# Semaphore thresholds of the recurrent scan, the fallback scan and the second-stage group pipeline: zero-valued waits removed, first group peeled

A Trainium2 kernel in raw Bass, reviewed for correctness before it was run.

## The reference

~~~python
import numpy as np
import jax
import jax.numpy as jnp
def _softmax(x, axis=-1):
    return jax.nn.softmax(x, axis=axis)
def _gelu(x):
    return jax.nn.gelu(x, approximate=True)
def _silu(x):
    return jax.nn.silu(x)
def _sigmoid(x):
    return jax.nn.sigmoid(x)
def _layernorm(x, axis=-1, eps=1e-05):
    m = jnp.mean(x, axis=axis, keepdims=True)
    v = jnp.var(x, axis=axis, keepdims=True)
    return (x - m) / jnp.sqrt(v + eps)
def _scatter_add(tgt, idx, src, axis=0):
    return tgt.at[idx].add(src)
def _segment_sum(src, seg, n):
    return jax.ops.segment_sum(src, seg, n)
kernel_name = 'mk_audio_tower_d1_tok_audfeat512_r4_f529a3'
def setup_inputs(seed: int=0):
    np.random.seed(seed)
    _w = jnp.asarray
    def _rec_inputs():
        import jax
        import jax.numpy as jnp
        _rk = jax.random.key(seed)
        x = -3.53888e-05 + 1.00021 * jax.random.normal(jax.random.fold_in(_rk, 1), (8, 750, 23), jnp.float32)
        return x
    x = _rec_inputs()
    def _L0_tok_setup():
        import jax, jax.numpy as jnp
        import numpy as np
        CONTEXT = 5
        DILATION = 1
        BN_EPS = 1e-05
        def _tdnn_forward(x, W, b, gamma, beta):
            B, T, D = x.shape
            L = T - (CONTEXT - 1) * DILATION
            frames = jnp.stack([jax.lax.dynamic_slice_in_dim(x, k * DILATION, L, axis=1) for k in range(CONTEXT)], axis=2)
            patches = frames.reshape(B, L, CONTEXT * D)
            y = jnp.einsum('blf,of->blo', patches, W) + b
            y = jax.nn.relu(y)
            mean = jnp.mean(y, axis=(0, 1))
            var = jnp.var(y, axis=(0, 1))
            y = (y - mean) * jax.lax.rsqrt(var + BN_EPS) * gamma + beta
            return y
        key = jax.random.key(seed)
        k1, k2, k3 = jax.random.split(key, 3)
        B, T, D, O = (64, 1024, 23, 128)
        x = jax.random.normal(k1, (B, T, D), dtype=jnp.float32)
        fan_in = D * CONTEXT
        bound = 1.0 / np.sqrt(fan_in)
        W = jax.random.uniform(k2, (O, fan_in), dtype=jnp.float32, minval=-bound, maxval=bound)
        b = jax.random.uniform(k3, (O,), dtype=jnp.float32, minval=-bound, maxval=bound)
        gamma = jnp.ones((O,), dtype=jnp.float32)
        beta = jnp.zeros((O,), dtype=jnp.float32)
        return {'x': x, 'W': W, 'b': b, 'gamma': gamma, 'beta': beta}
    _L0_tok_all = _L0_tok_setup()
    _L0_tok_in = {k: v for k, v in _L0_tok_all.items() if k in ('W', 'b', 'gamma', 'beta')}
    del _L0_tok_all
    def _L0_attn_setup():
        import jax, jax.numpy as jnp
        import numpy as np
        B, T, I, H, O = (32, 128, 128, 256, 128)
        key = jax.random.key(seed)
        ks = jax.random.split(key, 7)
        s_ih = 1.0 / np.sqrt(H)
        s_lin = 1.0 / np.sqrt(H)
        return {'x': jax.random.normal(ks[0], (B, T, I), dtype=jnp.float32), 'W_ih': jax.random.uniform(ks[1], (H, I), jnp.float32, -s_ih, s_ih), 'W_hh': jax.random.uniform(ks[2], (H, H), jnp.float32, -s_ih, s_ih), 'b_ih': jax.random.uniform(ks[3], (H,), jnp.float32, -s_ih, s_ih), 'b_hh': jax.random.uniform(ks[4], (H,), jnp.float32, -s_ih, s_ih), 'W_out': jax.random.uniform(ks[5], (O, H), jnp.float32, -s_lin, s_lin), 'b_out': jax.random.uniform(ks[6], (O,), jnp.float32, -s_lin, s_lin)}
    _L0_attn_all = _L0_attn_setup()
    _L0_attn_in = {k: v for k, v in _L0_attn_all.items() if k in ('W_ih', 'W_hh', 'b_ih', 'b_hh', 'W_out', 'b_out')}
    del _L0_attn_all
    def _L0_ffn_setup():
        import jax, jax.numpy as jnp
        import numpy as np
        B, T, H = (8, 2048, 128)
        E, R = (4, 16)
        SCALE = 0.04
        key = jax.random.key(seed)
        ks = jax.random.split(key, 7)
        return {'x': jax.random.normal(ks[0], (B, T, H), jnp.float32), 'gate_w': jax.random.normal(ks[1], (E, H), jnp.float32) * SCALE, 'thr_w': jax.random.normal(ks[2], (1, H), jnp.float32) * SCALE, 'fc1_w': jax.random.normal(ks[3], (E, H, H), jnp.float32) * SCALE, 'lora_A': jax.random.normal(ks[4], (E, H, R), jnp.float32) * SCALE, 'lora_B': jax.random.normal(ks[5], (E, R, H), jnp.float32) * SCALE, 'fc2_w': jax.random.normal(ks[6], (E, H, H), jnp.float32) * SCALE}
    _L0_ffn_all = _L0_ffn_setup()
    _L0_ffn_in = {k: v for k, v in _L0_ffn_all.items() if k in ('gate_w', 'thr_w', 'fc1_w', 'lora_A', 'lora_B', 'fc2_w')}
    del _L0_ffn_all
    return {'x': x, 'L0_tok_W': _L0_tok_in['W'], 'L0_tok_b': _L0_tok_in['b'], 'L0_tok_gamma': _L0_tok_in['gamma'], 'L0_tok_beta': _L0_tok_in['beta'], 'L0_attn_W_ih': _L0_attn_in['W_ih'], 'L0_attn_W_hh': _L0_attn_in['W_hh'], 'L0_attn_b_ih': _L0_attn_in['b_ih'], 'L0_attn_b_hh': _L0_attn_in['b_hh'], 'L0_attn_W_out': _L0_attn_in['W_out'], 'L0_attn_b_out': _L0_attn_in['b_out'], 'L0_ffn_gate_w': _L0_ffn_in['gate_w'], 'L0_ffn_thr_w': _L0_ffn_in['thr_w'], 'L0_ffn_fc1_w': _L0_ffn_in['fc1_w'], 'L0_ffn_lora_A': _L0_ffn_in['lora_A'], 'L0_ffn_lora_B': _L0_ffn_in['lora_B'], 'L0_ffn_fc2_w': _L0_ffn_in['fc2_w']}
def reference(x, L0_tok_W, L0_tok_b, L0_tok_gamma, L0_tok_beta, L0_attn_W_ih, L0_attn_W_hh, L0_attn_b_ih, L0_attn_b_hh, L0_attn_W_out, L0_attn_b_out, L0_ffn_gate_w, L0_ffn_thr_w, L0_ffn_fc1_w, L0_ffn_lora_A, L0_ffn_lora_B, L0_ffn_fc2_w):
    import jax
    import jax.numpy as jnp
    def _L0_tok_ref(x, W, b, gamma, beta):
        import jax, jax.numpy as jnp
        import numpy as np
        CONTEXT = 5
        DILATION = 1
        BN_EPS = 1e-05
        def _tdnn_forward(x, W, b, gamma, beta):
            B, T, D = x.shape
            L = T - (CONTEXT - 1) * DILATION
            frames = jnp.stack([jax.lax.dynamic_slice_in_dim(x, k * DILATION, L, axis=1) for k in range(CONTEXT)], axis=2)
            patches = frames.reshape(B, L, CONTEXT * D)
            y = jnp.einsum('blf,of->blo', patches, W) + b
            y = jax.nn.relu(y)
            mean = jnp.mean(y, axis=(0, 1))
            var = jnp.var(y, axis=(0, 1))
            y = (y - mean) * jax.lax.rsqrt(var + BN_EPS) * gamma + beta
            return y
        return _tdnn_forward(x, W, b, gamma, beta)
    def _L0_attn_ref(x, W_ih, W_hh, b_ih, b_hh, W_out, b_out):
        import jax, jax.numpy as jnp
        import numpy as np
        B, T, I, H, O = (32, 128, 128, 256, 128)
        xp = jnp.einsum('bti,hi->bth', x, W_ih) + b_ih + b_hh
        h0 = jnp.zeros((x.shape[0], W_hh.shape[0]), dtype=x.dtype)
        def step(h, xp_t):
            h = jax.nn.relu(xp_t + h @ W_hh.T)
            return (h, h)
        _, hs = jax.lax.scan(step, h0, jnp.swapaxes(xp, 0, 1))
        hs = jnp.swapaxes(hs, 0, 1)
        return jnp.einsum('bth,oh->bto', hs, W_out) + b_out
    def _L0_ffn_ref(x, gate_w, thr_w, fc1_w, lora_A, lora_B, fc2_w):
        import jax, jax.numpy as jnp
        import numpy as np
        B, T, H = (8, 2048, 128)
        E, R = (4, 16)
        SCALE = 0.04
        b, t, h = x.shape
        e = gate_w.shape[0]
        xf = x.reshape(-1, h)
        gate_logits = jax.nn.softmax(xf @ gate_w.T, axis=-1)
        thresholds = jax.nn.sigmoid(xf @ thr_w.T) * (1.0 / e)
        adapted = gate_logits - thresholds
        selected = (adapted >= 0).astype(xf.dtype)
        weights = adapted * selected
        wsum = jnp.sum(weights, axis=-1, keepdims=True)
        wsum = jnp.where(wsum == 0, jnp.ones_like(wsum), wsum)
        weights = weights / wsum
        hidden = jax.nn.relu(jnp.einsum('ni,ehi->neh', xf, fc1_w))
        lo = jnp.einsum('neh,ehr->ner', hidden, lora_A)
        lo = jnp.einsum('ner,ero->neo', lo, lora_B)
        expert_out = jnp.einsum('neo,edo->ned', lo, fc2_w)
        out = jnp.einsum('ne,ned->nd', weights, expert_out)
        return out.reshape(b, t, h)
    h = _L0_tok_ref(x, L0_tok_W, L0_tok_b, L0_tok_gamma, L0_tok_beta)
    h = h + _L0_attn_ref(_layernorm(h, axis=-1), L0_attn_W_ih, L0_attn_W_hh, L0_attn_b_ih, L0_attn_b_hh, L0_attn_W_out, L0_attn_b_out)
    h = h + _L0_ffn_ref(_layernorm(h, axis=-1), L0_ffn_gate_w, L0_ffn_thr_w, L0_ffn_fc1_w, L0_ffn_lora_A, L0_ffn_lora_B, L0_ffn_fc2_w)
    return h
_drawn_inputs = setup_inputs
def setup_inputs(seed=0):
    import zlib
    import numpy as np
    out = dict(_drawn_inputs(seed))
    spreads = {'L0_tok_gamma': (1.0, 0.2), 'L0_tok_beta': (0.0, 0.1)}
    factors = {'L0_attn_b_ih': 4.233,
     'L0_attn_b_hh': 3.959,
     'L0_ffn_gate_w': 8.0,
     'L0_ffn_thr_w': 8.0,
     'L0_ffn_fc1_w': 8.0,
     'L0_ffn_lora_A': 8.0,
     'L0_ffn_lora_B': 8.0,
     'L0_ffn_fc2_w': 8.0}
    for name, (base, spread) in spreads.items():
        noise = np.random.default_rng([zlib.crc32(name.encode()), seed]).standard_normal(out[name].shape)
        drawn = base * np.exp(spread * noise) if base else spread * noise
        out[name] = jnp.asarray(drawn.astype(out[name].dtype))
    for name, factor in factors.items():
        out[name] = (out[name] * factor).astype(out[name].dtype)
    return out
~~~

## The kernel before

This version passed the check below.

Parts that the change does not touch are left out, as marked.

~~~python
from contextlib import ExitStack
import concourse.bass as bass
from concourse import mybir
ALU = mybir.AluOpType
ACT = mybir.ActivationFunctionType
AX_X = mybir.AxisListType.X
F32 = mybir.dt.float32
I32 = mybir.dt.int32
P = 128
EPS = 1e-5
def audio_tower(nc, x, tok_w, tok_b, tok_gamma, tok_beta, w_ih, w_hh, b_ih, b_hh, w_out, b_out,
                gate_w, thr_w, fc1_w, lora_a, lora_b, fc2_w, out):
    B, T, D = x.shape
    FEAT, PATCH = tok_w.shape
    CONTEXT = PATCH // D
    HID = w_hh.shape[0]
    KH = HID // P
    E, R = lora_a.shape[0], lora_a.shape[2]
    L = T - CONTEXT + 1
    CHUNKS = P // B
    G = 4
    STEPS = -(-L // (CHUNKS * G)) * G
    GROUPS = STEPS // G
    WARM = 20
    LAST = L - (CHUNKS - 1) * STEPS
    W = G * P
    XW = (G + CONTEXT - 1) * D
    ER = 32
    FULL = LAST // G
    CUT = LAST % G
    TOL = 2.0 ** -20
    assert KH == 2 and FEAT == P and E * ER == P and GROUPS % 2 == 0 and WARM % G == 0
    assert FULL % 2 == 0 and 0 < CUT < G and LAST > 0 and WARM // G == GROUPS // 2 - 1
    COLS = (CHUNKS - 1) * B
    with ExitStack() as ctx:
        def sb(name, shape, dt=F32):
            return ctx.enter_context(nc.sbuf_tensor(name, shape, dt))
        def sem(name):
            return ctx.enter_context(nc.semaphore(name))
# ... lines 40 to 60 left out
        adapt = sb("adapt", [P, P])
        x_sb = sb("x_sb", [P, (STEPS + CONTEXT - 1) * D])
        x_piece = sb("x_piece", [P, 2, XW])
        patch_t = sb("patch_t", [PATCH, 2, W])
# ... lines 65 to 77 left out
        a_in = sb("a_in", [P, GROUPS * W])
        state = sb("state", [P, KH, STEPS + 1, P])
        h_feat = sb("h_feat", [P, W])
        z_feat = sb("z_feat", [P, W])
# ... lines 82 to 99 left out
        cmp_col = sb("cmp_col", [P, 4])
        ok_row = sb("ok_row", [1, P])
        ok_f = sb("ok_f", [1, 1])
        ok_i = sb("ok_i", [1, 1], I32)
        bank = [ctx.enter_context(nc.psum_tensor(f"bank{i}", [P, W], F32)) for i in range(8)]
        names = """ident_zero ident_made x_landed x_landed2 w_landed rnn_landed ffn_landed zeroed x_zeroed
            prep_done prep_copied adapt_done
            piece_ready patch_done patch_copied y_done y_ready bn_stats_done bn_step bn_pool
            hb_ready h_done h_kept ln_mv_ready ln_step z_ready z_done a_ready
            pre0 pre1 state0 state1
            diff_done diff_turned cmp_step cmp_turned ok_ready
            redo_pre redo_state redo_carry
            wout_done hf_ready h2_done h2_ready h2_stats mv2_ready ln2_step z2_ready z2_done zf_ready
            gate_sum gate_done logit_ready logit_turned gate_step exp_ready w_ready w_turned wf_ready
            fc1_done hidden_act hidden_dve low_done low_ready mix_done out_ready stored"""
        S = {n: sem(n) for n in names.split()}
        def wait_apart(eng, name, value):
            eng.wait_ge(S[name], value)
            eng.nop(nofuse=True)
        rb = [[bank[0], bank[1]], [bank[2], bank[3]]]
        block = ctx.enter_context(nc.Block())
        prep = [
            [(tokw_raw[:, :], P, PATCH), (vec_raw[:, :], 8, P)],
            [(wih_raw[:, m, :], P, P) for m in range(KH)],
            [(whh_raw[:, m, k * P:(k + 1) * P], P, P) for m in range(KH) for k in range(KH)],
            [(wout_raw[:, k * P:(k + 1) * P], P, P) for k in range(KH)]
            + [(gate_raw[:, :], ER, P), (lorab_raw[:, :], E * R, P)],
            [(fc1_raw[:, e, :], P, P) for e in range(E)],
            [(fc2_raw[:, e, :], P, P) for e in range(E)],
        ]
        PREP_LOADS = [("w_landed", 7), ("rnn_landed", 2), ("rnn_landed", 2), ("ffn_landed", 7),
                      ("ffn_landed", 7), ("ffn_landed", 7)]
        N_PREP = len(prep)
        @block.sync
        def _(sp):
            rows = STEPS + CONTEXT - 1
            early = (2 * G + CONTEXT - 1) * D
            def x_rows(a, b):
                sp.dma_start(x_sb[0:COLS, a:b], bass.AP(tensor=x.tensor, offset=a,
                             ap=[[STEPS * D, CHUNKS - 1], [T * D, B], [1, b - a]]))\
                    .then_inc(S["x_landed" if a == 0 else "x_landed2"], 16)
            x_rows(0, early)
            sp.dma_start(tokw_raw[:, :], tok_w).then_inc(S["w_landed"], 16)
# ... lines 143 to 145 left out
            sp.dma_start(x_sb[COLS:P, 0:(LAST + CONTEXT - 1) * D],
                         bass.AP(tensor=x.tensor, offset=(CHUNKS - 1) * STEPS * D,
                                 ap=[[T * D, B], [1, (LAST + CONTEXT - 1) * D]])).then_inc(S["x_landed"], 16)
            x_rows(early, rows * D)
# ... lines 150 to 154 left out
            def store(c0, n_chunks, g, steps):
                sp.dma_start(
                    bass.AP(tensor=out.tensor, offset=(c0 * STEPS + G * g) * P,
                            ap=[[STEPS * P, n_chunks], [L * P, B], [1, steps * P]]),
                    o_sb[c0 * B:(c0 + n_chunks) * B, 0:steps * P]).then_inc(S["stored"], 16)
            with sp.Fori(0, FULL) as g:
                sp.wait_ge(S["out_ready"], g + 1)
                store(0, CHUNKS, g, G)
            sp.wait_ge(S["out_ready"], FULL + 1)
            store(0, CHUNKS - 1, FULL, G)
            store(CHUNKS - 1, 1, FULL, CUT)
            with sp.Fori(FULL + 1, GROUPS) as g:
                sp.wait_ge(S["out_ready"], g + 1)
                store(0, CHUNKS - 1, g, G)
            sp.wait_ge(S["stored"], 16 * (GROUPS + 1))
        @block.gpsimd
        def _(pool):
            nc.gpsimd.memset(ident[:, :], 0.0).then_inc(S["ident_zero"], 1)
            pool.wait_ge(S["ident_zero"], 1)
            nc.gpsimd.affine_select(out=ident[:, :], in_=ident[:, :], compare_op=ALU.not_equal, fill=1.0,
                                    base=0, pattern=[[-1, P]], channel_multiplier=1).then_inc(S["ident_made"], 1)
            nc.gpsimd.memset(half_neg[:, :], -0.5)
            pool.wait_ge(S["x_landed"], 32)
            def piece(g, half):
                nc.gpsimd.tensor_copy(x_piece[:, half, :], x_sb[:, bass.ds(g * (G * D), XW)])\
                    .then_inc(S["piece_ready"], 1)
            piece(0, 0)
            piece(1, 1)
            pool.wait_ge(S["x_landed2"], 16)
            with pool.Fori(1, GROUPS // 2) as p:
                for half in range(2):
                    pool.wait_ge(S["patch_done"], 2 * p + (half - 1))
                    piece(2 * p + half, half)
            pool.wait_ge(S["bn_step"], 1)
            nc.gpsimd.tensor_scalar(bn_tmp[:, 0:1], bn_mv[:, 1:2], EPS, None, ALU.add).then_inc(S["bn_pool"], 1)
            pool.wait_ge(S["bn_pool"], 1)
            nc.gpsimd.tensor_tensor(bn_tmp[:, 1:2], bn_tmp[:, 0:1], half_neg[:, 0:1], ALU.pow)\
                .then_inc(S["bn_pool"], 1)
            with pool.Fori(0, GROUPS // 2) as q:
                gp = (q + GROUPS // 4) % (GROUPS // 2)
                for half in range(2):
                    wait_apart(pool, "ln_mv_ready", 2 * q + half + 1)
                    nc.gpsimd.tensor_scalar(ln_ve[:, half, :], ln_mv[:, half, :, 1], EPS, None, ALU.add)\
                        .then_inc(S["ln_step"], 1)
                    pool.wait_ge(S["ln_step"], 4 * q + 2 * half + 1)
                    nc.gpsimd.tensor_tensor(ln_rs[:, half, :], ln_ve[:, half, :], half_neg[:, :], ALU.pow)\
                        .then_inc(S["ln_step"], 1)
            with pool.Fori(0, GROUPS) as g:
                wait_apart(pool, "mv2_ready", g + 1)
                nc.gpsimd.tensor_scalar(ln_ve[:, 0, :], ln_mv[:, 0, :, 1], EPS, None, ALU.add)\
                    .then_inc(S["ln2_step"], 1)
                pool.wait_ge(S["ln2_step"], 2 * g + 1)
                nc.gpsimd.tensor_tensor(ln_rs[:, 0, :], ln_ve[:, 0, :], half_neg[:, :], ALU.pow)\
                    .then_inc(S["ln2_step"], 1)
                pool.wait_ge(S["gate_step"], 10 * g + 10)
                wait_apart(pool, "w_turned", g)
                for j in range(G):
                    last = nc.gpsimd.tensor_scalar(
                        w_wide[:, j, :, :], g_wr[:, j, :].unsqueeze(2).to_broadcast([P, E, ER]),
                        g_ws[:, j:j + 1], None, ALU.mult)
                last.then_inc(S["w_ready"], 1)
        @block.scalar
        def _(act):
            for r, v in ((4, b_ih), (6, b_hh)):
                act.dma_start(vec_raw[r:r + 2, :], v.rearrange("(m h) -> m h", m=KH))\
                    .then_inc(S["w_landed"], 16)
            act.dma_start(wih_raw[:, :, :], w_ih.rearrange("(m h) i -> h m i", m=KH)).then_inc(S["rnn_landed"], 16)
            act.dma_start(whh_raw[:, :, :], w_hh.rearrange("(m h) i -> h m i", m=KH)).then_inc(S["rnn_landed"], 16)
            act.dma_start(wout_raw[:, :], w_out).then_inc(S["ffn_landed"], 16)
            act.wait_ge(S["zeroed"], 1)
            act.dma_start(gate_raw[0:E, :], gate_w).then_inc(S["ffn_landed"], 16)
            act.dma_start(gate_raw[E:E + 1, :], thr_w).then_inc(S["ffn_landed"], 16)
            def copied(dst, src):
# ... lines 228 to 231 left out
            act.wait_ge(S["prep_copied"], 1)
            with act.Fori(0, GROUPS // 2) as p:
                for half in range(2):
                    act.wait_ge(S["y_done"], 2 * p + half + 1)
                    nc.scalar.activation(y_sb[:, bass.ds((2 * p + half) * W, W)], bank[6 + half][:, :],
                                         ACT.Relu, bias=vecs[:, 0:1]).then_inc(S["y_ready"], 1)
            act.wait_ge(S["prep_done"], 2)
# ... lines 239 to 253 left out
            def bn_apply(g, half):
                nc.scalar.activation(hb[:, half, :], y_sb[:, bass.ds(g * W, W)], ACT.Identity,
                                     bias=bn_ab[:, 2:3], scale=bn_ab[:, 0:1]).then_inc(S["hb_ready"], 1)
            act.wait_ge(S["bn_step"], 4)
# ... lines 258 to 262 left out
            def ln1_b(q, half):
                gp = (q + GROUPS // 4) % (GROUPS // 2)
                act.wait_ge(S["z_done"], 2 * q + half + 1)
                copied(a_in[:, bass.ds((2 * gp + half) * W, W)], bank[6 + half][:, :]).then_inc(S["a_ready"], 1)
            def relu1(n, slot, a, src0, src1):
                act.wait_ge(S["pre1"], n + 1)
                nc.scalar.activation(state[:, 1, slot, a:a + src1], rb[1][src0][:, 0:src1], ACT.Relu,
                                     bias=bias_h[:, 1:2]).then_inc(S["state1"], 1)
            ln1_a(0, 0, False)
            ln1_a(0, 1, False)
            ln1_b(0, 0)
            ln1_b(0, 1)
            with act.Fori(0, WARM // G) as i:
                ln1_a(i + 1, 0, True)
                relu1(G * i, 1, B, 0, COLS)
                ln1_a(i + 1, 1, True)
                relu1(G * i + 1, 0, B, 1, COLS)
                relu1(G * i + 2, 1, B, 0, COLS)
                ln1_b(i + 1, 0)
                relu1(G * i + 3, 0, B, 1, COLS)
                ln1_b(i + 1, 1)
            with act.Fori(0, GROUPS) as g:
                for j in range(G):
                    relu1(WARM + G * g + j, bass.ds(G * g + j + 1, 1), 0, j % 2, P)
            def stage1(g):
                act.wait_ge(S["wout_done"], g + 1)
                act.wait_ge(S["h2_done"], g)
                nc.scalar.activation(h_feat[:, :], bank[0][:, :], ACT.Identity, bias=vecs[:, 3:4])\
                    .then_inc(S["hf_ready"], 1)
            def stage1b(g):
                act.wait_ge(S["z2_done"], g + 1)
                act.wait_ge(S["fc1_done"], E * g)
                copied(z_feat[:, :], bank[2][:, :]).then_inc(S["zf_ready"], 1)
            def stage2(g, more):
                act.wait_ge(S["gate_done"], g + 1)
                copied(logit_f[:, :], bank[3][:, 0:P]).then_inc(S["logit_ready"], 1)
                act.wait_ge(S["fc1_done"], E * g + 1)
                act.wait_ge(S["low_done"], g)
                nc.scalar.activation(hidden[:, 0, :], bank[4][:, :], ACT.Relu).then_inc(S["hidden_act"], 1)
                if more:
                    stage1(g + 1)
                act.wait_ge(S["gate_step"], 10 * g + 3)
                nc.scalar.activation(g_exp[:, :, :], g_in[:, :, :], ACT.Exp).then_inc(S["exp_ready"], 1)
                act.wait_ge(S["fc1_done"], E * g + 3)
                nc.scalar.activation(hidden[:, 2, :], bank[4][:, :], ACT.Relu).then_inc(S["hidden_act"], 1)
                act.wait_ge(S["fc1_done"], E * g + 4)
                nc.scalar.activation(hidden[:, 3, :], bank[5][:, :], ACT.Relu).then_inc(S["hidden_act"], 1)
                act.wait_ge(S["w_turned"], g + 1)
                act.wait_ge(S["low_ready"], g)
                copied(w_feat[:, :], bank[3][:, :]).then_inc(S["wf_ready"], 1)
                if more:
                    stage1b(g + 1)
            stage1(0)
            stage1b(0)
            with act.Fori(0, GROUPS - 1) as g:
                stage2(g, True)
            stage2(GROUPS - 1, False)
        @block.vector
        def _(dve):
            tail_cols = (LAST + CONTEXT - 1) * D
            nc.vector.memset(x_sb[96:P, tail_cols:], 0.0).then_inc(S["x_zeroed"], 1)
            nc.vector.memset(gate_raw[:, :], 0.0)
            nc.vector.memset(lora_a_sb[:, :, :], 0.0)
            nc.vector.memset(state[:, :, 0:2, :], 0.0)
            nc.vector.memset(lorab_t[:, :, :], 0.0).then_inc(S["zeroed"], 1)
            def patch_copy(g, half, again):
                dve.wait_ge(S["patch_done"], g + 1)
                if again:
                    dve.wait_ge(S["y_done"], g - 1)
                nc.vector.tensor_copy(patch_t[:, half, :], bank[4 + half][0:PATCH, :])\
                    .then_inc(S["patch_copied"], 1)
            def stats(g, kind):
                wait_apart(dve, "y_ready", g + 1)
                if kind == "full":
                    nc.vector.bn_stats(bn_st[:, bass.ds(g, 1), :], y_sb[:, bass.ds(g * W, W)])\
                        .then_inc(S["bn_stats_done"], 1)
                elif kind == "short":
                    v = y_sb[:, bass.ds(g * W, W)].rearrange("p (j c) -> p j c", j=G)
                    nc.vector.bn_stats(bn_st[:, bass.ds(g, 1), :], v[:, :, 0:COLS])\
                        .then_inc(S["bn_stats_done"], 1)
                else:
                    v = y_sb[:, g * W:(g + 1) * W].rearrange("p (j c) -> p j c", j=G)
                    nc.vector.bn_stats(bn_st[:, g, :], y_sb[:, g * W:g * W + CUT * P])
# ... lines 346 to 348 left out
            stats(0, "full")
            with dve.Fori(1, FULL // 2) as p:
                patch_copy(2 * p, 0, True)
                stats(2 * p - 1, "full")
                patch_copy(2 * p + 1, 1, True)
                stats(2 * p, "full")
            patch_copy(FULL, 0, True)
            stats(FULL - 1, "full")
            patch_copy(FULL + 1, 1, True)
            stats(FULL, "cut")
            with dve.Fori(FULL // 2 + 1, GROUPS // 2) as p:
                patch_copy(2 * p, 0, True)
                stats(2 * p - 1, "short")
# ... lines 362 to 375 left out
            def ln1_stats(q, half):
                gp = (q + GROUPS // 4) % (GROUPS // 2)
                dve.wait_ge(S["h_done"], 2 * q + half + 1)
                for j in range(G):
                    nc.vector.bn_stats(ln_st[:, half, j, :], bank[4 + half][:, j * P:(j + 1) * P])
                nc.vector.tensor_copy(h_tok[:, bass.ds((2 * gp + half) * W, W)], bank[4 + half][:, :])\
                    .then_inc(S["h_kept"], 1)
                wait_apart(dve, "h_kept", 2 * q + half + 1)
# ... lines 384 to 386 left out
            def ln1_norm(q, half, again):
# ... lines 388 to 391 left out
                for j in range(G):
                    last = nc.vector.tensor_scalar(
                        z_sb[:, half, j * P:(j + 1) * P],
                        h_tok[:, bass.ds((2 * gp + half) * W + j * P, P)],
                        ln_mv[:, half, j, 0:1], ln_rs[:, half, j:j + 1], ALU.subtract, ALU.mult)
                last.then_inc(S["z_ready"], 1)
            def relu0(n, slot, a, parity, cols):
                dve.wait_ge(S["pre0"], n + 1)
                nc.vector.tensor_scalar(state[:, 0, slot, a:a + cols], rb[0][parity][:, 0:cols],
                                        bias_h[:, 0:1], 0.0, ALU.add, ALU.max).then_inc(S["state0"], 1)
            ln1_stats(0, 0)
            ln1_stats(0, 1)
            ln1_norm(0, 0, False)
            ln1_norm(0, 1, False)
            with dve.Fori(0, WARM // G) as i:
                relu0(G * i, 1, B, 0, COLS)
                ln1_stats(i + 1, 0)
                relu0(G * i + 1, 0, B, 1, COLS)
                ln1_stats(i + 1, 1)
                relu0(G * i + 2, 1, B, 0, COLS)
                ln1_norm(i + 1, 0, True)
                relu0(G * i + 3, 0, B, 1, COLS)
                ln1_norm(i + 1, 1, True)
            with dve.Fori(0, GROUPS) as g:
                for j in range(G):
                    relu0(WARM + G * g + j, bass.ds(G * g + j + 1, 1), 0, j % 2, P)
            dve.wait_ge(S["state0"], WARM + STEPS)
            dve.wait_ge(S["state1"], WARM + STEPS)
            nc.vector.tensor_tensor(diff[:, :, 0:COLS], state[:, :, 0, B:P], state[:, :, STEPS, 0:COLS],
                                    ALU.subtract).then_inc(S["diff_done"], 1)
            dve.wait_ge(S["diff_turned"], 1)
            turned = [bank[i][0:COLS, 0:KH * P] for i in (4, 5)]
            nc.vector.tensor_reduce(cmp_col[0:COLS, 0:1], turned[0], AX_X, ALU.max)
            nc.vector.tensor_reduce(cmp_col[0:COLS, 1:2], turned[0], AX_X, ALU.min)
            nc.vector.tensor_reduce(cmp_col[0:COLS, 2:3], turned[1], AX_X, ALU.max).then_inc(S["cmp_step"], 1)
            dve.wait_ge(S["cmp_step"], 1)
            nc.vector.scalar_tensor_tensor(cmp_col[0:COLS, 3:4], cmp_col[0:COLS, 1:2], -1.0,
                                           cmp_col[0:COLS, 0:1], ALU.mult, ALU.max).then_inc(S["cmp_step"], 1)
            dve.wait_ge(S["cmp_step"], 2)
# ... lines 431 to 435 left out
            nc.vector.tensor_copy(ok_i[:, :], ok_f[:, :]).then_inc(S["ok_ready"], 1)
            dve.wait_ge(S["ok_ready"], 1)
            ok = dve.value_load(ok_i[0:1, 0:1], min_val=0, max_val=1)
            with dve.If(ok == 0):
                def redo_step(n, s, col):
                    dve.wait_ge(S["redo_pre"], n + 1)
                    for m in range(KH):
                        last = nc.vector.tensor_scalar(
                            state[:, m, bass.ds(s + 1, 1), bass.ds(col, B)], bank[m][:, 0:B],
                            bias_h[:, m:m + 1], 0.0, ALU.add, ALU.max)
                    last.then_inc(S["redo_state"], 1)
                with dve.Fori(0, CHUNKS - 1) as c:
                    with dve.Fori(0, STEPS) as s:
                        redo_step(c * STEPS + s, s, c * B)
                    dve.wait_ge(S["redo_state"], (c + 1) * STEPS)
                    nc.vector.tensor_copy(state[:, :, 0, bass.ds(c * B + B, B)],
                                          state[:, :, STEPS, bass.ds(c * B, B)]).then_inc(S["redo_carry"], 1)
                with dve.Fori(0, STEPS) as s:
                    redo_step((CHUNKS - 1) * STEPS + s, s, COLS)
            dve.end_ifs()
            def stage1(g):
                dve.wait_ge(S["h2_done"], g + 1)
                nc.vector.tensor_tensor(h_tok[:, bass.ds(g * W, W)], bank[1][:, :],
                                        h_tok[:, bass.ds(g * W, W)], ALU.add).then_inc(S["h2_ready"], 1)
                wait_apart(dve, "h2_ready", g + 1)
                for j in range(G):
                    last = nc.vector.bn_stats(ln_st[:, 0, j, :], h_tok[:, bass.ds(g * W + j * P, P)])
                last.then_inc(S["h2_stats"], 1)
                wait_apart(dve, "h2_stats", g + 1)
                for j in range(G):
                    last = nc.vector.bn_aggr(ln_mv[:, 0, j, :], ln_st[:, 0, j, :])
                last.then_inc(S["mv2_ready"], 1)
            def stage1b(g):
                dve.wait_ge(S["ln2_step"], 2 * g + 2)
                dve.wait_ge(S["z2_done"], g)
                for j in range(G):
                    last = nc.vector.tensor_scalar(
                        z_sb[:, 0, j * P:(j + 1) * P], h_tok[:, bass.ds(g * W + j * P, P)],
                        ln_mv[:, 0, j, 0:1], ln_rs[:, 0, j:j + 1], ALU.subtract, ALU.mult)
                last.then_inc(S["z2_ready"], 1)
            def bc(v, n):
                return v.unsqueeze(2).to_broadcast([P, G, n])
            def gates(g):
                k = 10 * g
                def step(n, instr):
                    instr.then_inc(S["gate_step"], 1)
# ... lines 482 to 498 left out
                step(7, nc.vector.tensor_tensor(g_w[:, :, :], g_p[:, :, :], bc(g_inv[:, 1, :], E), ALU.subtract))
                step(8, nc.vector.tensor_scalar(g_wr[:, :, :], g_w[:, :, :], 0.0, None, ALU.max))
                nc.vector.tensor_reduce(g_sum[:, :], g_wr[:, :, :], AX_X, ALU.add).then_inc(S["gate_sum"], 1)
                dve.wait_ge(S["gate_sum"], 2 * g + 1)
                nc.vector.scalar_tensor_tensor(g_sum1[:, :], g_sum[:, :], 0.0, g_sum[:, :],
                                               ALU.is_equal, ALU.add).then_inc(S["gate_sum"], 1)
                dve.wait_ge(S["gate_sum"], 2 * g + 2)
                nc.vector.reciprocal(g_ws[:, :], g_sum1[:, :]).then_inc(S["gate_step"], 2)
            def stage2(g, more, stores):
                gates(g)
                dve.wait_ge(S["fc1_done"], E * g + 2)
                dve.wait_ge(S["low_done"], g)
                nc.vector.tensor_scalar(hidden[:, 1, :], bank[5][:, :], 0.0, None, ALU.max)\
                    .then_inc(S["hidden_dve"], 1)
                gates_b(g)
                if more:
                    stage1(g + 1)
                    stage1b(g + 1)
                dve.wait_ge(S["wf_ready"], g + 1)
                dve.wait_ge(S["low_done"], g + 1)
                dve.wait_ge(S["mix_done"], g)
                nc.vector.tensor_tensor(low[:, :], bank[6][:, :], w_feat[:, :], ALU.mult).then_inc(S["low_ready"], 1)
                dve.wait_ge(S["mix_done"], g + 1)
                dve.wait_ge(S["stored"], 16 * (g + stores))
                nc.vector.tensor_tensor(o_sb[:, :], bank[7][:, :], h_tok[:, bass.ds(g * W, W)], ALU.add)\
                    .then_inc(S["out_ready"], 1)
            stage1(0)
            stage1b(0)
            with dve.Fori(0, FULL + 1) as g:
                stage2(g, True, 0)
            with dve.Fori(FULL + 1, GROUPS - 1) as g:
                stage2(g, True, 1)
            stage2(GROUPS - 1, False, 1)
        @block.tensor
        def _(pe):
            def turn(b, n):
                name, loads = PREP_LOADS[n]
                pe.wait_ge(S[name], 16 * loads)
                for i, (src, rows, cols) in enumerate(prep[n]):
                    last = nc.tensor.transpose(bank[b][0:cols, i * P:i * P + rows], src, ident[0:rows, 0:rows])
# ... lines 539 to 562 left out
            tdnn(2, 0, True)
            with pe.Fori(2, GROUPS // 2) as p:
                patches(2 * p, 0, True)
                tdnn(2 * p - 1, 1, True)
# ... lines 567 to 591 left out
                    pe.wait_ge(S["a_ready"], 2 * q + half - 1)
                for j in range(G):
                    last = nc.tensor.transpose(bank[6 + half][:, j * P:(j + 1) * P],
                                               z_sb[:, half, j * P:(j + 1) * P], ident[:, :])
                last.then_inc(S["z_done"], 1)
            def project(parity, col, cols):
                for m in range(KH):
                    nc.tensor.matmul(rb[m][parity][:, 0:cols], wih_t[:, m * P:(m + 1) * P],
                                     a_in[:, bass.ds(col, cols)], start=True, stop=False)
            def recur(n, parity, rhs, cols):
                for k in range(KH):
                    pe.wait_ge(S["state0" if k == 0 else "state1"], n)
                    for m in range(KH):
                        mm = nc.tensor.matmul(rb[m][parity][:, 0:cols], whh_t[:, (m * KH + k) * P:(m * KH + k + 1) * P],
                                              rhs(k), start=False, stop=(k == KH - 1))
                        if k == KH - 1:
                            mm.then_inc(S["pre0" if m == 0 else "pre1"], 1)
            ln1_turn(0, 0, False)
            ln1_turn(0, 1, False)
            ln1_back(0, 0, False)
            ln1_back(0, 1, False)
            pe.wait_ge(S["a_ready"], 2)
            WARM_COL = (STEPS - WARM) * P
            project(0, WARM_COL, COLS)
            pe.wait_ge(S["zeroed"], 1)
            with pe.Fori(0, WARM // G - 1) as i:
                for j in range(G):
                    recur(G * i + j, j % 2, lambda k: state[:, k, j % 2, B:P], COLS)
                    if j == G - 1:
                        pe.wait_ge(S["a_ready"], i + 3)
                    project((j + 1) % 2, WARM_COL + (G * i + j + 1) * P, COLS)
                    (ln1_turn if j < 2 else ln1_back)(i + 1, j % 2, True)
            i = WARM // G - 1
            for j in range(G):
                recur(G * i + j, j % 2, lambda k: state[:, k, j % 2, B:P], COLS)
                if j < G - 1:
                    project((j + 1) % 2, WARM_COL + (G * i + j + 1) * P, COLS)
                (ln1_turn if j < 2 else ln1_back)(i + 1, j % 2, True)
            project(0, 0, P)
            def main_steps(g, more):
                for j in range(G):
                    recur(WARM + G * g + j, j % 2, lambda k: state[:, k, bass.ds(G * g + j, 1), :], P)
                    if j < G - 1 or more:
                        if j == G - 1:
                            pe.wait_ge(S["a_ready"], GROUPS)
                        project((j + 1) % 2, (G * g + j + 1) * P, P)
            with pe.Fori(0, GROUPS - 1) as g:
                main_steps(g, True)
            main_steps(GROUPS - 1, False)
            pe.wait_ge(S["diff_done"], 1)
            for k in range(KH):
                nc.tensor.transpose(bank[4][0:COLS, k * P:(k + 1) * P], diff[:, k, 0:COLS], ident[:, :])
                last = nc.tensor.transpose(bank[5][0:COLS, k * P:(k + 1) * P], state[:, k, STEPS, 0:COLS],
                                           ident[:, :])
            last.then_inc(S["diff_turned"], 1)
# ... lines 647 to 651 left out
            with pe.If(ok == 0):
                def redo_step(n, s, col):
                    pe.wait_ge(S["redo_state"], n)
                    for m in range(KH):
                        nc.tensor.matmul(bank[m][:, 0:B], wih_t[:, m * P:(m + 1) * P],
                                         a_in[:, bass.ds(s * P + col, B)], start=True, stop=False)
                        for k in range(KH):
                            last = nc.tensor.matmul(
                                bank[m][:, 0:B], whh_t[:, (m * KH + k) * P:(m * KH + k + 1) * P],
                                state[:, k, bass.ds(s, 1), bass.ds(col, B)], start=False, stop=(k == KH - 1))
                    last.then_inc(S["redo_pre"], 1)
                with pe.Fori(0, CHUNKS - 1) as c:
                    wait_apart(pe, "redo_carry", c)
                    with pe.Fori(0, STEPS) as s:
                        redo_step(c * STEPS + s, s, c * B)
                pe.wait_ge(S["redo_carry"], CHUNKS - 1)
                with pe.Fori(0, STEPS) as s:
                    redo_step((CHUNKS - 1) * STEPS + s, s, COLS)
                pe.wait_ge(S["redo_state"], CHUNKS * STEPS)
            pe.end_ifs()
            def w_out_sum(g):
                pe.wait_ge(S["hf_ready"], g)
                for k in range(KH):
                    mm = nc.tensor.matmul(bank[0][:, :], wout_t[:, k * P:(k + 1) * P],
                                          state[:, k, bass.ds(G * g + 1, G), :], start=(k == 0), stop=(k == KH - 1))
                mm.then_inc(S["wout_done"], 1)
            def turn4(dst, src, wait, value, done):
                pe.wait_ge(S[wait], value)
                for j in range(G):
                    last = nc.tensor.transpose(dst[:, j * P:(j + 1) * P], src(j), ident[:, :])
                last.then_inc(S[done], 1)
            def h_turn(g):
                pe.wait_ge(S["h2_ready"], g)
                turn4(bank[1], lambda j: h_feat[:, j * P:(j + 1) * P], "hf_ready", g + 1, "h2_done")
            def z_turn(g):
                pe.wait_ge(S["zf_ready"], g)
                turn4(bank[2], lambda j: z_sb[:, 0, j * P:(j + 1) * P], "z2_ready", g + 1, "z2_done")
            def fc1(g, e):
                if e == 2:
                    pe.wait_ge(S["hidden_act"], 3 * g + 1)
                elif e == 3:
                    pe.wait_ge(S["hidden_dve"], g + 1)
                elif e == 0:
                    pe.wait_ge(S["hidden_act"], 3 * g)
                nc.tensor.matmul(bank[4 + e % 2][:, :], fc1_t[:, e * P:(e + 1) * P], z_feat[:, :],
                                 start=True, stop=True).then_inc(S["fc1_done"], 1)
            def stage2(g, more):
                pe.wait_ge(S["zf_ready"], g + 1)
                pe.wait_ge(S["wf_ready"], g)
                for j in range(G):
                    last = nc.tensor.matmul(bank[3][ER * j:ER * (j + 1), 0:P], gate_t[:, :],
                                            z_feat[:, j * P:(j + 1) * P], start=True, stop=True)
                last.then_inc(S["gate_done"], 1)
                fc1(g, 0)
                pe.wait_ge(S["logit_ready"], g + 1)
                nc.tensor.transpose(bank[3][:, P:2 * P], logit_f[:, :], ident[:, :]).then_inc(S["logit_turned"], 1)
                fc1(g, 1)
                if more:
                    w_out_sum(g + 1)
                fc1(g, 2)
                if more:
                    h_turn(g + 1)
                fc1(g, 3)
                turn4(bank[3], lambda j: w_wide[:, j, :, :], "w_ready", g + 1, "w_turned")
                pe.wait_ge(S["hidden_act"], 3 * g + 3)
                pe.wait_ge(S["hidden_dve"], g + 1)
                pe.wait_ge(S["low_ready"], g)
                for e in range(E):
                    last = nc.tensor.matmul(bank[6][ER * e:ER * (e + 1), :], lora_a_sb[:, e, :], hidden[:, e, :],
                                            start=True, stop=True)
                last.then_inc(S["low_done"], 1)
                if more:
                    z_turn(g + 1)
                pe.wait_ge(S["low_ready"], g + 1)
                pe.wait_ge(S["out_ready"], g)
                for j in range(G):
                    last = nc.tensor.matmul(bank[7][:, j * P:(j + 1) * P], low[:, j * P:(j + 1) * P], adapt[:, :],
                                            start=True, stop=True)
                last.then_inc(S["mix_done"], 1)
            w_out_sum(0)
            h_turn(0)
            z_turn(0)
            with pe.Fori(0, GROUPS - 1) as g:
                stage2(g, True)
            stage2(GROUPS - 1, False)
_INS = ['x', 'L0_tok_W', 'L0_tok_b', 'L0_tok_gamma', 'L0_tok_beta', 'L0_attn_W_ih', 'L0_attn_W_hh',
        'L0_attn_b_ih', 'L0_attn_b_hh', 'L0_attn_W_out', 'L0_attn_b_out', 'L0_ffn_gate_w', 'L0_ffn_thr_w',
        'L0_ffn_fc1_w', 'L0_ffn_lora_A', 'L0_ffn_lora_B', 'L0_ffn_fc2_w']
def kernel(**inputs):
    import numpy as _np
    import concourse.bacc as _bacc
    from concourse import mybir as _mybir
    from concourse.bass_utils import run_bass_kernel_spmd as _run
    nc = _bacc.Bacc("TRN2", target_bir_lowering=False, num_devices=1)
    arrays, args = {}, []
    for name in _INS:
        a = _np.ascontiguousarray(inputs[name])
        arrays[f"in_{name}_dram"] = a
        args.append(nc.dram_tensor(f"in_{name}_dram", a.shape, _mybir.dt.from_np(a.dtype), kind="ExternalInput").ap())
    B, T, D = inputs['x'].shape
    O, F = inputs['L0_tok_W'].shape
    out = nc.dram_tensor("out_dram", (B, T - F // D + 1, O), _mybir.dt.float32, kind="ExternalOutput").ap()
# ... lines 754 to 757 left out
~~~

## The change

The change removes semaphore waits whose threshold is zero. The initial clear of `state` now counts as the first increment of `state0` and `state1`, so every recurrence step waits for at least one. The sequential fallback scan folds `redo_carry` into `redo_state`, seeded by a fresh clear of the first chunk's initial state. In the second stage, group 0 is taken out of each engine's loop and a helper, `wait_past`, emits no wait when the threshold is the constant zero.

~~~diff
--- before.py
+++ after.py
@@ -107,13 +107,16 @@
             piece_ready patch_done patch_copied y_done y_ready bn_stats_done bn_step bn_pool
             hb_ready h_done h_kept ln_mv_ready ln_step z_ready z_done a_ready
             pre0 pre1 state0 state1
             diff_done diff_turned cmp_step cmp_turned ok_ready
-            redo_pre redo_state redo_carry
+            redo_pre redo_state
             wout_done hf_ready h2_done h2_ready h2_stats mv2_ready ln2_step z2_ready z2_done zf_ready
             gate_sum gate_done logit_ready logit_turned gate_step exp_ready w_ready w_turned wf_ready
             fc1_done hidden_act hidden_dve low_done low_ready mix_done out_ready stored"""
         S = {n: sem(n) for n in names.split()}
+        def wait_past(eng, name, value):
+            if not (isinstance(value, int) and value == 0):
+                eng.wait_ge(S[name], value)
         def wait_apart(eng, name, value):
             eng.wait_ge(S[name], value)
             eng.nop(nofuse=True)
         rb = [[bank[0], bank[1]], [bank[2], bank[3]]]
@@ -198,22 +201,26 @@
                         .then_inc(S["ln_step"], 1)
                     pool.wait_ge(S["ln_step"], 4 * q + 2 * half + 1)
                     nc.gpsimd.tensor_tensor(ln_rs[:, half, :], ln_ve[:, half, :], half_neg[:, :], ALU.pow)\
                         .then_inc(S["ln_step"], 1)
-            with pool.Fori(0, GROUPS) as g:
+            def stage_pool(g):
                 wait_apart(pool, "mv2_ready", g + 1)
                 nc.gpsimd.tensor_scalar(ln_ve[:, 0, :], ln_mv[:, 0, :, 1], EPS, None, ALU.add)\
                     .then_inc(S["ln2_step"], 1)
                 pool.wait_ge(S["ln2_step"], 2 * g + 1)
                 nc.gpsimd.tensor_tensor(ln_rs[:, 0, :], ln_ve[:, 0, :], half_neg[:, :], ALU.pow)\
                     .then_inc(S["ln2_step"], 1)
                 pool.wait_ge(S["gate_step"], 10 * g + 10)
-                wait_apart(pool, "w_turned", g)
+                if not isinstance(g, int):
+                    wait_apart(pool, "w_turned", g)
                 for j in range(G):
                     last = nc.gpsimd.tensor_scalar(
                         w_wide[:, j, :, :], g_wr[:, j, :].unsqueeze(2).to_broadcast([P, E, ER]),
                         g_ws[:, j:j + 1], None, ALU.mult)
                 last.then_inc(S["w_ready"], 1)
+            stage_pool(0)
+            with pool.Fori(1, GROUPS) as g:
+                stage_pool(g)
         @block.scalar
         def _(act):
             for r, v in ((4, b_ih), (6, b_hh)):
                 act.dma_start(vec_raw[r:r + 2, :], v.rearrange("(m h) -> m h", m=KH))\
@@ -285,20 +292,20 @@
                 for j in range(G):
                     relu1(WARM + G * g + j, bass.ds(G * g + j + 1, 1), 0, j % 2, P)
             def stage1(g):
                 act.wait_ge(S["wout_done"], g + 1)
-                act.wait_ge(S["h2_done"], g)
+                wait_past(act, "h2_done", g)
                 nc.scalar.activation(h_feat[:, :], bank[0][:, :], ACT.Identity, bias=vecs[:, 3:4])\
                     .then_inc(S["hf_ready"], 1)
             def stage1b(g):
                 act.wait_ge(S["z2_done"], g + 1)
-                act.wait_ge(S["fc1_done"], E * g)
+                wait_past(act, "fc1_done", E * g)
                 copied(z_feat[:, :], bank[2][:, :]).then_inc(S["zf_ready"], 1)
             def stage2(g, more):
                 act.wait_ge(S["gate_done"], g + 1)
                 copied(logit_f[:, :], bank[3][:, 0:P]).then_inc(S["logit_ready"], 1)
                 act.wait_ge(S["fc1_done"], E * g + 1)
-                act.wait_ge(S["low_done"], g)
+                wait_past(act, "low_done", g)
                 nc.scalar.activation(hidden[:, 0, :], bank[4][:, :], ACT.Relu).then_inc(S["hidden_act"], 1)
                 if more:
                     stage1(g + 1)
                 act.wait_ge(S["gate_step"], 10 * g + 3)
@@ -307,24 +314,26 @@
                 nc.scalar.activation(hidden[:, 2, :], bank[4][:, :], ACT.Relu).then_inc(S["hidden_act"], 1)
                 act.wait_ge(S["fc1_done"], E * g + 4)
                 nc.scalar.activation(hidden[:, 3, :], bank[5][:, :], ACT.Relu).then_inc(S["hidden_act"], 1)
                 act.wait_ge(S["w_turned"], g + 1)
-                act.wait_ge(S["low_ready"], g)
+                wait_past(act, "low_ready", g)
                 copied(w_feat[:, :], bank[3][:, :]).then_inc(S["wf_ready"], 1)
                 if more:
                     stage1b(g + 1)
             stage1(0)
             stage1b(0)
-            with act.Fori(0, GROUPS - 1) as g:
+            stage2(0, True)
+            with act.Fori(1, GROUPS - 1) as g:
                 stage2(g, True)
             stage2(GROUPS - 1, False)
         @block.vector
         def _(dve):
             tail_cols = (LAST + CONTEXT - 1) * D
             nc.vector.memset(x_sb[96:P, tail_cols:], 0.0).then_inc(S["x_zeroed"], 1)
             nc.vector.memset(gate_raw[:, :], 0.0)
             nc.vector.memset(lora_a_sb[:, :, :], 0.0)
-            nc.vector.memset(state[:, :, 0:2, :], 0.0)
+            nc.vector.memset(state[:, 0, 0:2, :], 0.0).then_inc(S["state0"], 1)
+            nc.vector.memset(state[:, 1, 0:2, :], 0.0).then_inc(S["state1"], 1)
             nc.vector.memset(lorab_t[:, :, :], 0.0).then_inc(S["zeroed"], 1)
             def patch_copy(g, half, again):
                 dve.wait_ge(S["patch_done"], g + 1)
                 if again:
@@ -414,10 +423,10 @@
                 ln1_norm(i + 1, 1, True)
             with dve.Fori(0, GROUPS) as g:
                 for j in range(G):
                     relu0(WARM + G * g + j, bass.ds(G * g + j + 1, 1), 0, j % 2, P)
-            dve.wait_ge(S["state0"], WARM + STEPS)
-            dve.wait_ge(S["state1"], WARM + STEPS)
+            dve.wait_ge(S["state0"], WARM + STEPS + 1)
+            dve.wait_ge(S["state1"], WARM + STEPS + 1)
             nc.vector.tensor_tensor(diff[:, :, 0:COLS], state[:, :, 0, B:P], state[:, :, STEPS, 0:COLS],
                                     ALU.subtract).then_inc(S["diff_done"], 1)
             dve.wait_ge(S["diff_turned"], 1)
             turned = [bank[i][0:COLS, 0:KH * P] for i in (4, 5)]
@@ -443,14 +452,15 @@
                         last = nc.vector.tensor_scalar(
                             state[:, m, bass.ds(s + 1, 1), bass.ds(col, B)], bank[m][:, 0:B],
                             bias_h[:, m:m + 1], 0.0, ALU.add, ALU.max)
                     last.then_inc(S["redo_state"], 1)
+                nc.vector.memset(state[:, :, 0, 0:B], 0.0).then_inc(S["redo_state"], 1)
                 with dve.Fori(0, CHUNKS - 1) as c:
                     with dve.Fori(0, STEPS) as s:
                         redo_step(c * STEPS + s, s, c * B)
-                    dve.wait_ge(S["redo_state"], (c + 1) * STEPS)
+                    dve.wait_ge(S["redo_state"], (c + 1) * (STEPS + 1))
                     nc.vector.tensor_copy(state[:, :, 0, bass.ds(c * B + B, B)],
-                                          state[:, :, STEPS, bass.ds(c * B, B)]).then_inc(S["redo_carry"], 1)
+                                          state[:, :, STEPS, bass.ds(c * B, B)]).then_inc(S["redo_state"], 1)
                 with dve.Fori(0, STEPS) as s:
                     redo_step((CHUNKS - 1) * STEPS + s, s, COLS)
             dve.end_ifs()
             def stage1(g):
@@ -466,9 +476,9 @@
                     last = nc.vector.bn_aggr(ln_mv[:, 0, j, :], ln_st[:, 0, j, :])
                 last.then_inc(S["mv2_ready"], 1)
             def stage1b(g):
                 dve.wait_ge(S["ln2_step"], 2 * g + 2)
-                dve.wait_ge(S["z2_done"], g)
+                wait_past(dve, "z2_done", g)
                 for j in range(G):
                     last = nc.vector.tensor_scalar(
                         z_sb[:, 0, j * P:(j + 1) * P], h_tok[:, bass.ds(g * W + j * P, P)],
                         ln_mv[:, 0, j, 0:1], ln_rs[:, 0, j:j + 1], ALU.subtract, ALU.mult)
@@ -506,26 +516,27 @@
                 nc.vector.reciprocal(g_ws[:, :], g_sum1[:, :]).then_inc(S["gate_step"], 2)
             def stage2(g, more, stores):
                 gates(g)
                 dve.wait_ge(S["fc1_done"], E * g + 2)
-                dve.wait_ge(S["low_done"], g)
+                wait_past(dve, "low_done", g)
                 nc.vector.tensor_scalar(hidden[:, 1, :], bank[5][:, :], 0.0, None, ALU.max)\
                     .then_inc(S["hidden_dve"], 1)
                 gates_b(g)
                 if more:
                     stage1(g + 1)
                     stage1b(g + 1)
                 dve.wait_ge(S["wf_ready"], g + 1)
                 dve.wait_ge(S["low_done"], g + 1)
-                dve.wait_ge(S["mix_done"], g)
+                wait_past(dve, "mix_done", g)
                 nc.vector.tensor_tensor(low[:, :], bank[6][:, :], w_feat[:, :], ALU.mult).then_inc(S["low_ready"], 1)
                 dve.wait_ge(S["mix_done"], g + 1)
-                dve.wait_ge(S["stored"], 16 * (g + stores))
+                wait_past(dve, "stored", 16 * (g + stores))
                 nc.vector.tensor_tensor(o_sb[:, :], bank[7][:, :], h_tok[:, bass.ds(g * W, W)], ALU.add)\
                     .then_inc(S["out_ready"], 1)
             stage1(0)
             stage1b(0)
-            with dve.Fori(0, FULL + 1) as g:
+            stage2(0, True, 0)
+            with dve.Fori(1, FULL + 1) as g:
                 stage2(g, True, 0)
             with dve.Fori(FULL + 1, GROUPS - 1) as g:
                 stage2(g, True, 1)
             stage2(GROUPS - 1, False, 1)
@@ -599,9 +610,9 @@
                     nc.tensor.matmul(rb[m][parity][:, 0:cols], wih_t[:, m * P:(m + 1) * P],
                                      a_in[:, bass.ds(col, cols)], start=True, stop=False)
             def recur(n, parity, rhs, cols):
                 for k in range(KH):
-                    pe.wait_ge(S["state0" if k == 0 else "state1"], n)
+                    pe.wait_ge(S["state0" if k == 0 else "state1"], n + 1)
                     for m in range(KH):
                         mm = nc.tensor.matmul(rb[m][parity][:, 0:cols], whh_t[:, (m * KH + k) * P:(m * KH + k + 1) * P],
                                               rhs(k), start=False, stop=(k == KH - 1))
                         if k == KH - 1:
@@ -660,18 +671,16 @@
                                 bank[m][:, 0:B], whh_t[:, (m * KH + k) * P:(m * KH + k + 1) * P],
                                 state[:, k, bass.ds(s, 1), bass.ds(col, B)], start=False, stop=(k == KH - 1))
                     last.then_inc(S["redo_pre"], 1)
                 with pe.Fori(0, CHUNKS - 1) as c:
-                    wait_apart(pe, "redo_carry", c)
                     with pe.Fori(0, STEPS) as s:
-                        redo_step(c * STEPS + s, s, c * B)
-                pe.wait_ge(S["redo_carry"], CHUNKS - 1)
+                        redo_step(c * (STEPS + 1) + s + 1, s, c * B)
                 with pe.Fori(0, STEPS) as s:
-                    redo_step((CHUNKS - 1) * STEPS + s, s, COLS)
-                pe.wait_ge(S["redo_state"], CHUNKS * STEPS)
+                    redo_step((CHUNKS - 1) * (STEPS + 1) + s + 1, s, COLS)
+                pe.wait_ge(S["redo_state"], CHUNKS * (STEPS + 1))
             pe.end_ifs()
             def w_out_sum(g):
-                pe.wait_ge(S["hf_ready"], g)
+                wait_past(pe, "hf_ready", g)
                 for k in range(KH):
                     mm = nc.tensor.matmul(bank[0][:, :], wout_t[:, k * P:(k + 1) * P],
                                           state[:, k, bass.ds(G * g + 1, G), :], start=(k == 0), stop=(k == KH - 1))
                 mm.then_inc(S["wout_done"], 1)
@@ -680,25 +689,25 @@
                 for j in range(G):
                     last = nc.tensor.transpose(dst[:, j * P:(j + 1) * P], src(j), ident[:, :])
                 last.then_inc(S[done], 1)
             def h_turn(g):
-                pe.wait_ge(S["h2_ready"], g)
+                wait_past(pe, "h2_ready", g)
                 turn4(bank[1], lambda j: h_feat[:, j * P:(j + 1) * P], "hf_ready", g + 1, "h2_done")
             def z_turn(g):
-                pe.wait_ge(S["zf_ready"], g)
+                wait_past(pe, "zf_ready", g)
                 turn4(bank[2], lambda j: z_sb[:, 0, j * P:(j + 1) * P], "z2_ready", g + 1, "z2_done")
             def fc1(g, e):
                 if e == 2:
                     pe.wait_ge(S["hidden_act"], 3 * g + 1)
                 elif e == 3:
                     pe.wait_ge(S["hidden_dve"], g + 1)
                 elif e == 0:
-                    pe.wait_ge(S["hidden_act"], 3 * g)
+                    wait_past(pe, "hidden_act", 3 * g)
                 nc.tensor.matmul(bank[4 + e % 2][:, :], fc1_t[:, e * P:(e + 1) * P], z_feat[:, :],
                                  start=True, stop=True).then_inc(S["fc1_done"], 1)
             def stage2(g, more):
                 pe.wait_ge(S["zf_ready"], g + 1)
-                pe.wait_ge(S["wf_ready"], g)
+                wait_past(pe, "wf_ready", g)
                 for j in range(G):
                     last = nc.tensor.matmul(bank[3][ER * j:ER * (j + 1), 0:P], gate_t[:, :],
                                             z_feat[:, j * P:(j + 1) * P], start=True, stop=True)
                 last.then_inc(S["gate_done"], 1)
@@ -714,25 +723,26 @@
                 fc1(g, 3)
                 turn4(bank[3], lambda j: w_wide[:, j, :, :], "w_ready", g + 1, "w_turned")
                 pe.wait_ge(S["hidden_act"], 3 * g + 3)
                 pe.wait_ge(S["hidden_dve"], g + 1)
-                pe.wait_ge(S["low_ready"], g)
+                wait_past(pe, "low_ready", g)
                 for e in range(E):
                     last = nc.tensor.matmul(bank[6][ER * e:ER * (e + 1), :], lora_a_sb[:, e, :], hidden[:, e, :],
                                             start=True, stop=True)
                 last.then_inc(S["low_done"], 1)
                 if more:
                     z_turn(g + 1)
                 pe.wait_ge(S["low_ready"], g + 1)
-                pe.wait_ge(S["out_ready"], g)
+                wait_past(pe, "out_ready", g)
                 for j in range(G):
                     last = nc.tensor.matmul(bank[7][:, j * P:(j + 1) * P], low[:, j * P:(j + 1) * P], adapt[:, :],
                                             start=True, stop=True)
                 last.then_inc(S["mix_done"], 1)
             w_out_sum(0)
             h_turn(0)
             z_turn(0)
-            with pe.Fori(0, GROUPS - 1) as g:
+            stage2(0, True)
+            with pe.Fori(1, GROUPS - 1) as g:
                 stage2(g, True)
             stage2(GROUPS - 1, False)
 _INS = ['x', 'L0_tok_W', 'L0_tok_b', 'L0_tok_gamma', 'L0_tok_beta', 'L0_attn_W_ih', 'L0_attn_W_hh',
         'L0_attn_b_ih', 'L0_attn_b_hh', 'L0_attn_W_out', 'L0_attn_b_out', 'L0_ffn_gate_w', 'L0_ffn_thr_w',
~~~

## The check

The check is the build for the chip, then a run in the instruction-level simulator with its race detector on. The run must end, and the outputs must be finite and agree with the reference within bounds. The ways it can end:

A. it passes
B. a data race: two accesses to the same memory (SBUF, PSUM or DRAM) that nothing orders, a PSUM bank conflict among them
C. a semaphore race: a wait that different increments can meet, or an increment or clear that is not ordered with a wait and can change what the wait sees
D. deadlock or hang: instructions wait on each other for ever, whether the build finds the cycle, the simulator stops, or the run times out
E. NaN or inf turns up in an output or on the way
F. wrong values: finite, but they differ from the reference by more than the check allows
G. a read of memory that was never written or still holds another tile's data, or an access out of bounds
H. the build refuses the kernel: no space, an operand or instruction that the hardware rules do not allow, or a check of the builder such as low-precision accumulation
I. the chip stops the program with an error

## The review, before the run

Shapes give L=746, CHUNKS=16, STEPS=48, GROUPS=12, WARM=20, LAST=26, FULL=6, CUT=2 and COLS=120.

**`state0` / `state1` counts.** The two memsets add one each. There are 20+48=68 calls of `relu0` and of `relu1`, so each semaphore ends at 69. The final DVE waits ask for `WARM + STEPS + 1` = 69. `recur(n)` waits for `n + 1`, which is the clear plus `n` activations. The largest n is 67, so the last wait is 68. All exact.

**Two engines on `state1`.** DVE adds the first increment and ACT the rest. `relu1(0)` waits for `pre1 >= 1`. That comes from a matmul issued after PE passed `state1 >= 1`, which only the DVE memset can meet. Later waits follow the same chain, so no ACT increment can stand in for the clear. `state0` is incremented only by DVE.

**Memory behind those counts.** The memset of `state[:, 1, 0:2, :]` precedes ACT's write to slot 1 through memset, PE wait, `pre1`, ACT. The DVE half goes through `pre0`. The columns 0:B of slot 0 stay zero, because warm-up writes start at column B. `project` reuses a `rb` bank only after `recur(n)` waited for both activations of step n-1, as before. `pe.wait_ge(S["zeroed"], 1)` is still there too.

**Fallback scan.**
- The memset brings `redo_state` to 1, and PE's first step waits for 0*49+0+1 = 1.
- Step 47 of chunk 0 waits for 48, and DVE then reaches 49 = `(c + 1) * (STEPS + 1)`.
- The carry copy makes 50, and PE's chunk 1, step 0 waits for 49+1 = 50.
- After 15 chunks the count is 1+15*49 = 736. The last chunk's first wait is 15*49+1 = 736, and the end is 784 = 16*49, which is PE's last wait.
- DVE's `redo_pre` index remains `c * STEPS + s`, which is right because PE adds one per step and none per carry.
- DVE makes every increment of `redo_state`. The new memset follows DVE's waits for all activations and for `diff_turned`, so no earlier PE read of slot 0 is in flight.
- For these inputs `W_hh` is unscaled, roughly a 0.4 contraction per step. Twenty warm steps should pass the 2^-20 test, so this branch is probably not taken.

**Peeled loops.** PE, ACT and DVE run `stage2(0, True…)`, then loops from 1, then group 11. DVE covers 0, 1..6, 7..10, 11. Pool runs 0, then 1..11. Each group runs once per engine, in the old order. Integer group arguments were already used by `stage2(GROUPS - 1, …)` and `stage1(0)`.

**Dropped waits.** `wait_past` skips only a Python integer equal to zero; the loop values here are not `int`s, so their waits are emitted. A `>= 0` wait orders nothing. The first uses close as follows:
- `w_out_sum(0)` overwrites bank 0 and reads both `state` halves after `diff_done`, which DVE raises after both 69 waits.
- `stage1b(0)` writes `z_sb` after the warm-up transposes, through PE order and `pre0`.
- `o_sb`, `low`, `hidden`, `w_wide` and `z_feat` have no earlier reader in this stage at group 0. Group 1 waits with thresholds of at least 1.

**Stores.** DVE at g=6 waits for 96, and at g=7 for 128 after the double store. Both are unchanged, and SP ends at 208 = 16*13.

**Pool.** Without the `w_turned` wait and nop at group 0, the `gate_step >= 10` wait comes directly before `tensor_scalar`. The same form already occurs after `bn_step`.

**Build.** The shown uses of `redo_carry` are all replaced, and one semaphore fewer is allocated. Slicing `state[:, 0, 0:2, :]` is a plain [128, 2, 128] pattern. Arithmetic is unchanged.

The place that deserves the least trust is `state1`, now shared by DVE and ACT, with the renumbered `redo_state` next. Both close by count.

A 0.92, B 0.02, C 0.025, D 0.015, E 0.002, F 0.005, G 0.003, H 0.008, I 0.002

Forecast: A

## The result

The version passed the check.

## Which parts matter

Each of these was run through the same check:

- the change without its part at lines 311 to 447 (from `act.wait_ge(S["low_ready"], g)`) of the kernel before: deadlocked ("DeadlockException: Deadlock detected! / simulate(): machine quiescent with 23 timeline(s) still parked — deadlock: /   core 0 I-1454: parked on DeviceAcquire { device: Engine { engine: PE, component: WAIT_STAGE }, role: OTHER, parts: DeviceParts { mask: 65535, mode: 0 } }")

## Why

**The clear as first increment.** `recur` now waits for `n + 1` on both state semaphores. Two memsets supply the extra one: `nc.vector.memset(state[:, 0, 0:2, :], 0.0).then_inc(S["state0"], 1)` and its twin on `state1`. With WARM=20 and STEPS=48 there are 68 activations per half. Each semaphore therefore ends at 69, the value of the final DVE waits, and the largest PE wait is 67+1=68.

The run with a part left out, read with the code order below, shows that these increments are needed. Its span, from line 311 to line 447 of the kernel before, covers:
- the last ACT edits;
- both memset increments;
- the two DVE thresholds;
- the seed memset of the fallback.

PE's `n + 1` stayed, and that run deadlocked. In code order, PE passes `pe.wait_ge(S["zeroed"], 1)` and reaches `recur(0)`, which waits for `state0 >= 1` before its first `whh_t` matmul. DVE reaches `relu0(0)`, which waits for `pre0 >= 1` before the activation that would raise `state0`. `pre0` rises only on a matmul of that same `recur(0)`, behind its waits on both state semaphores. PE waits for DVE and DVE for PE. The message names PE's wait stage, which fits, but it does not name the semaphore.

The opposite slip is leaving `recur` at `n` with the increments present. `recur(1)` could then start on the clear alone and read slot 1 before the first activation wrote it (not run).

**Two engines on `state1`.** DVE makes the first increment and ACT all the others. ACT's first one waits for `pre1`, which PE raises only after `state1 >= 1`, and at that point only the memset can meet that wait. So no ACT increment can stand in for the clear.

**The fallback's single counter.** DVE makes every increment of `redo_state`: one seed, 48 per chunk, and one carry after each of the first 15 chunks. That is 1+15*49+48=784, the last PE wait `CHUNKS * (STEPS + 1)`. Chunk 1, step 0 waits for `c * (STEPS + 1) + s + 1` = 50, which includes the carry copy. A threshold of 49 there would let PE read slot 0 before the carry (not run). `redo_pre` keeps `c * STEPS + s`, since PE adds nothing for a carry.

**Peeled groups and dropped waits.** `wait_past` skips only the integer 0, a wait that ordered nothing. At group 0, earlier chains close banks 0 to 4, and each group still runs once per engine:
- Banks 0 to 3 held the recurrence. `w_out_sum(0)`, `h_turn(0)`, `z_turn(0)` and the gate matmuls overwrite them after PE's `diff_done` wait. DVE raises `diff_done` only after both waits for 69.
- Bank 4 is overwritten by `fc1(0, 0)` after `zf_ready >= 1`. That follows DVE's `z2_ready` of group 0, which comes after the `tensor_reduce` reads.
- The loops run groups 0, 1 to 10, 11 on PE and ACT; 0, 1 to 6, 7 to 10, 11 on DVE; and 0, 1 to 11 on Pool. Starting a loop at 0 after the peel would run group 0 twice on that engine and shift its counts (not run).

**What is not settled.** The left-out part bundles several edits, and by the code its run stops at the first recurrence step, so it says nothing of the ACT peel or the seed memset. The bullets above do not trace banks 5 to 7; for them the argument is that a `>= 0` wait ordered nothing in the version that passed. Nothing shown says whether `dve.If(ok == 0)` was entered. If it was not, the fallback's numbers rest on the count above alone.

## On a chip

Nothing shown ran on a chip. The new waits rest on increments attached to the producing memset, copy or activation (in a fallback step, to the second of its two `tensor_scalar` instructions), and the Trainium skill's page "PSUM — Partial Sum Buffer" says such updates fire when the instruction completes. Whether the fallback branch works on a chip stays open, because no run shown is known to have entered it.

## The review in hindsight

The forecast of A was right. The deciding step was the count for the state semaphores, 68 activations plus one clear, together with the remark that at the first wait on `state1` only the DVE memset can meet it. The deadlocked run, which lacked the increments on both state semaphores, fits the reading that they are what lets the scan start. The `redo_state` totals, 50, 736 and 784, are also right.

One omission, not an error, is in "Dropped waits". The review closes bank 0 and several SBUF buffers at group 0, but does not name banks 1 to 7, whose first-use waits were dropped as well (bank 5 has no wait of its own at `fc1(g, 1)` and shares the `hidden_act` wait of `fc1(g, 0)`). Its general sentence, "A `>= 0` wait orders nothing", does cover them, since the version that had passed had no more order there. The `diff_done` and `zf_ready` chains would have closed banks 1 to 4 directly.

## What to carry to other kernels

When an initial clear becomes the first increment of a semaphore, move the producer and every threshold together. The run that kept the raised PE threshold without the increments deadlocked, since by the code the first wait could be met only by work that depended on it. Recount the total from the first increment to the last wait, and check who can meet each wait when two engines raise one semaphore. When a branch may not have run, a pass may say nothing of the counts inside it, so work them out by hand.
